# A change to a kernel

A Trainium2 kernel in raw Bass. Each change is traced through the code before it is run; then its result is given, and at the end why.

## The inputs

From the reference program:

~~~python
kernel_name = 'mk_gnn_ffn_d1_gnn_r32_0107b0'
~~~

The reference program's inputs, by name, type and shape:

~~~text
x: float32 [625, 256]
src: int32 [20000]
dst: int32 [20000]
L0_gnn_W0: float32 [512, 256]
L0_gnn_b0: float32 [256]
L0_gnn_W1: float32 [512, 256]
L0_gnn_b1: float32 [256]
L0_gnn_W2: float32 [512, 256]
L0_gnn_b2: float32 [256]
L0_gnn_Wf: float32 [1024, 256]
L0_gnn_bf: float32 [256]
L0_ffn_Wg: float32 [256, 8]
L0_ffn_bg: float32 [8]
L0_ffn_W1: float32 [8, 256, 512]
L0_ffn_b1: float32 [8, 512]
L0_ffn_W2: float32 [8, 512, 256]
L0_ffn_b2: float32 [8, 256]
~~~

## The kernel

This version passes the check below. Parts that the changes do not touch are left out, as marked.

~~~python
import concourse.bass as bass
from concourse import mybir
from contextlib import ExitStack
import numpy as np
NODES = 625
EDGES = 20000
D = 256
LEVELS = 3
EXPERTS = 8
HID = 512
EPS = 1e-5
P = 128
NT = -(-NODES // P)
NPAD = NT * P
LAST = NODES - (NT - 1) * P
KC = D // P
HC = HID // P
EP = 125
ET = EDGES // EP
EH = 2
EQ = ET // EH
assert EP * ET == EDGES and EQ * EH == ET and EQ <= P
CT = 5
CHUNKS = ET // CT
UNROLL = 4
TURNS = CHUNKS // UNROLL
WD = 48
AW = NPAD + WD
MAX_PASSES = -(-NODES // WD)
KEY = 1024
EXACT = 4096
COVER = EXACT // (CT * EP)
SEGMENTS = 4
MAX_TILES = (2 * NODES + EXPERTS * (P - 1)) // P
MIN_TILES = -(-2 * NODES // P)
AHEAD = 3
SLOT_TILES = MAX_TILES + AHEAD
def build(nc, x, src, dst, W, B, Wf, bf, Wg, bg, W1, b1, W2, b2, out):
    f32, f32r = mybir.dt.float32, mybir.dt.float32r
    bf16, i32, i16, u32 = mybir.dt.bfloat16, mybir.dt.int32, mybir.dt.int16, mybir.dt.uint32
    ALU = mybir.AluOpType
    ACT = mybir.ActivationFunctionType
    AX = mybir.AxisListType
    ds = bass.ds
    ys_dram = nc.dram_tensor("ys_rows", [MAX_TILES * P, D], f32, kind="Internal").ap()
    ctx = ExitStack()
    with ctx:
        def sb(name, shape, dt, scope=ctx):
            return scope.enter_context(nc.sbuf_tensor(name, shape, dt))
        def sem(name):
            return ctx.enter_context(nc.semaphore(name))
# ... lines 52 to 55 left out
        x_sb = sb("x_sb", [P, NT, D], f32)
        x1_sb = sb("x1_sb", [P, NT, D], f32)
        ident = sb("ident", [P, P], f32)
        ones_rowf = sb("ones_rowf", [1, P], f32)
        ones_sq = sb("ones_sq", [P, P], f32r)
        ones_bf = sb("ones_bf", [P, P], bf16)
        tri_bf = sb("tri_bf", [P, P], bf16)
# ... lines 63 to 65 left out
        rstd = sb("rstd", [P, NT], f32)
        var_eps = sb("var_eps", [P, NT], f32)
        newton = sb("newton", [P, NT], f32)
        iota_lo = sb("iota_lo", [P, P], i16)
        gnn = ExitStack()
        w_stage = sb("w_stage", [P, 3, KC, D], f32, gnn)
        w_hi = sb("w_hi", [P, 2, KC, 3 * D], f32r, gnn)
        w_lo = sb("w_lo", [P, 2, KC, 3 * D], f32r, gnn)
        b_rows = sb("b_rows", [LEVELS + 1, D], f32, gnn)
        b_hi = sb("b_hi", [LEVELS + 1, D], f32r, gnn)
        b_lo = sb("b_lo", [LEVELS + 1, D], f32r, gnn)
        row_pick = sb("row_pick", [LEVELS + 1, LEVELS + 1, P], f32r, gnn)
        a_f = sb("a_f", [P, NT, AW], f32, gnn)
        a_hi = sb("a_hi", [P, NT, AW], f32r, gnn)
        rdeg = sb("rdeg", [P, NPAD], f32, gnn)
        dg_f = sb("dg_f", [P, NT, P], f32, gnn)
        dg_hi = sb("dg_hi", [P, NT, P], f32r, gnn)
        ht_f = sb("ht_f", [P, KC, NPAD], f32, gnn)
        ht_hi = sb("ht_hi", [P, KC, NPAD], f32r, gnn)
        ht_lo = sb("ht_lo", [P, KC, NPAD], f32r, gnn)
# ... lines 86 to 92 left out
        lo_nat = sb("lo_nat", [EQ, EH, EP], i32, gnn)
        edge_nat = sb("edge_nat", [EQ, 2, EH, EP], f32, gnn)
        edge_key = sb("edge_key", [EP, ET], f32, gnn)
        edge_rel = sb("edge_rel", [EP, 2, ET], f32, gnn)
        edge_turn = sb("edge_turn", [EP, 2, UNROLL * CT], f32, gnn)
        span = sb("span", [CHUNKS, 2], f32, gnn)
        span_diag = sb("span_diag", [CHUNKS, 2, CHUNKS], f32, gnn)
        span_bc = sb("span_bc", [P, 2, CHUNKS], f32, gnn)
# ... lines 101 to 104 left out
        covers = sb("covers", [CHUNKS, CHUNKS], f32, gnn)
        cover_row = sb("cover_row", [1, 2], f32, gnn)
        meta = sb("meta", [1, 2], f32, gnn)
        meta_i = sb("meta_i", [1, 2], i32, gnn)
        base_i = sb("base_i", [1, CHUNKS], i32, gnn)
        iota_key = sb("iota_key", [P, NT, WD], i16, gnn)
        hot_lo = sb("hot_lo", [EP, UNROLL * CT, P], bf16, gnn)
        hot_key = sb("hot_key", [EP, UNROLL * CT, NT, WD], bf16, gnn)
        gnn.close()
        ffn = ExitStack()
        b1_bc = sb("b1_bc", [P, EXPERTS, HID], f32, ffn)
# ... lines 116 to 128 left out
        both = sb("both", [P, NT, EXPERTS], f32, ffn)
# ... lines 130 to 154 left out
        bank = [ctx.enter_context(nc.psum_tensor(f"bank{i}", [P, 512], f32)) for i in range(2)]
        cnt_ps = ctx.enter_context(nc.psum_tensor("cnt_ps", [P, 1024], f32))
        bank += [cnt_ps[:, 0:512], cnt_ps[:, 512:1024]]
        bank += [ctx.enter_context(nc.psum_tensor("bank4", [P, 512], f32))]
        g_ps = [ctx.enter_context(nc.psum_tensor(f"g_ps{i}", [P, 512], f32)) for i in range(3)]
        def g_tile(t):
            return g_ps[t // 2][:, (t % 2) * D:(t % 2) * D + D]
# ... lines 162 to 164 left out
        small_in = sem("small_in")
# ... lines 166 to 168 left out
        consts = sem("consts")
        x_zeroed = sem("x_zeroed")
        pool_chain = sem("pool_chain")
        w_split = sem("w_split")
        b_split = sem("b_split")
        ffn_consts = sem("ffn_consts")
        vec = sem("vec")
        edge_nat_done = sem("edge_nat_done")
        span_ready = sem("span_ready")
        span_ps = sem("span_ps")
        covers_ready = sem("covers_ready")
# ... lines 180 to 182 left out
        base_ready = sem("base_ready")
        a_zeroed = sem("a_zeroed")
        window_moved = sem("window_moved")
        pass_begun = sem("pass_begun")
# ... lines 187 to 189 left out
        xn_t_done = sem("xn_t_done")
        ht_hi_done = sem("ht_hi_done")
        ht_f_done = sem("ht_f_done")
        ht_ready = sem("ht_ready")
        turn_ready = sem("turn_ready")
        hot_chunk = sem("hot_chunk")
        chunk_free = sem("chunk_free")
        chunk_done = sem("chunk_done")
        a_written = sem("a_written")
        pane_free = sem("pane_free")
        a_complete = sem("a_complete")
        cnt_done = sem("cnt_done")
        dg_done = sem("dg_done")
# ... lines 203 to 233 left out
        HALVES = [(0, 3 * P), (3 * P, NPAD)]
        Z_OUT = [(h, c) for h in range(2) for c in range(KC)]
        def ys_bank(l, t):
            return (4, 2, 3)[t % 3] if l == 0 else (4, 0)[t % 2]
        SEG_TILES = [[0, 1], [2, 3], [4], []]
        def gather_ps():
            return bank[0][:, 0:D].rearrange("p (k s) -> p k s", k=KC)
        def passes(eng):
            return eng.value_load(meta_i[0:1, 0:1], min_val=1, max_val=MAX_PASSES)
        def window_start(eng, c):
            return eng.value_load(base_i[0:1, ds(c, 1)], min_val=0, max_val=NPAD)
        @block.sync
        def _(sp):
# ... lines 247 to 249 left out
            sp.wait_ge(x_zeroed, 1)
            sp.dma_start(x_sb[:, 0:NT - 1, :], x_rows).then_inc(x_in, 16)
            sp.dma_start(x_sb[0:LAST, NT - 1, :], x[(NT - 1) * P:NODES, :]).then_inc(x_in, 16)
            for i, b in enumerate(B + [bf]):
                sp.dma_start(b_rows[i:i + 1, :], b.unsqueeze(0)).then_inc(small_in, 16)
            for l in range(LEVELS + 1):
                if l:
                    sp.wait_ge(w_split, l)
# ... lines 258 to 287 left out
        def _(pool):
            n = [0]
            def chain(ins):
                n[0] += 1
                ins.then_inc(pool_chain, 1)
                pool.wait_ge(pool_chain, n[0])
            pool.memset(x_sb[:, NT - 1, :], 0.0).then_inc(x_zeroed, 1)
            chain(pool.memset(ident[:], 0.0))
            pool.affine_select(out=ident[:], in_=ident[:], compare_op=ALU.not_equal, fill=1.0, base=0,
                               pattern=[[-1, P]], channel_multiplier=1).then_inc(consts, 1)
            pool.iota(iota_lo[:], pattern=[[1, P]], base=0, channel_multiplier=0,
                      allow_small_or_imprecise_dtypes=True).then_inc(consts, 1)
            pool.iota(iota_key[:], pattern=[[KEY, NT], [1, WD]], base=0, channel_multiplier=0,
                      allow_small_or_imprecise_dtypes=True).then_inc(consts, 1)
            pool.iota(steps[:], pattern=[[WD, MAX_PASSES]], base=0, channel_multiplier=0,
                      allow_small_or_imprecise_dtypes=True).then_inc(consts, 1)
            pool.memset(ones_rowf[:], 1.0).then_inc(consts, 1)
            pool.memset(ones_sq[:].bitcast(f32), 1.0).then_inc(consts, 1)
            pool.memset(ones_bf[:], 1.0).then_inc(consts, 1)
            chain(pool.memset(tri_bf[:], 0.0))
            pool.affine_select(out=tri_bf[:], in_=tri_bf[:], compare_op=ALU.is_ge, fill=1.0, base=0,
                               pattern=[[-1, P]], channel_multiplier=1).then_inc(consts, 1)
            pool.memset(a_f[:], 0.0).then_inc(a_zeroed, 1)
            pool.memset(a_hi[:].bitcast(f32), 0.0).then_inc(a_zeroed, 1)
            pool.wait_ge(consts, 1)
            pool.tensor_copy(row_pick[:], ident[0:LEVELS + 1, 0:LEVELS + 1].unsqueeze(2)
                             .broadcast_to((LEVELS + 1, LEVELS + 1, P))).then_inc(b_split, 1)
            pool.wait_ge(small_in, 16 * (LEVELS + 1))
            chain(pool.tensor_copy(b_hi[:], b_rows[:]))
            pool.tensor_tensor(b_lo[:], b_rows[:], b_hi[:].bitcast(f32), ALU.subtract).then_inc(b_split, 1)
            def split_weights(l):
                r = l % 2
                pool.wait_ge(w_in[l], 32 if l < LEVELS else 16)
                if l >= 2:
                    pool.wait_ge(z_done if l - 2 < LEVELS else g_done, 4 * (l - 1))
                parts = [(2, w_stage[:, 2, :, :])]
                if l < LEVELS:
                    chain(pool.tensor_tensor(w_stage[:, 0, :, :], w_stage[:, 0, :, :], w_stage[:, 1, :, :], ALU.subtract))
                    parts = [(0, w_stage[:, 1, :, :]), (1, w_stage[:, 0, :, :]), (2, w_stage[:, 2, :, :])]
                for i, part in parts:
                    pool.tensor_copy(w_hi[:, r, :, i * D:(i + 1) * D], part).then_inc(pool_chain, 1)
                    n[0] += 1
                pool.wait_ge(pool_chain, n[0])
                for i, part in parts:
                    pool.tensor_tensor(w_lo[:, r, :, i * D:(i + 1) * D], part,
                                       w_hi[:, r, :, i * D:(i + 1) * D].bitcast(f32), ALU.subtract)\
                        .then_inc(pool_chain, 1)
                    n[0] += 1
                pool.wait_ge(pool_chain, n[0])
                pool.sem_inc(w_split, 1)
            for l in range(LEVELS + 1):
                split_weights(l)
            pool.wait_ge(x1_ready, NT)
            pool.iota(iota_e[:], pattern=[[0, NT], [1, EXPERTS]], base=0, channel_multiplier=0,
                      allow_small_or_imprecise_dtypes=True).then_inc(ffn_consts, 1)
            pool.iota(node_id[:], pattern=[[P, NT]], base=0, channel_multiplier=1,
# ... lines 344 to 362 left out
        def _(act):
            act.wait_ge(var_ready, 1)
            act.activation(std[:], var_eps[:], ACT.Sqrt).then_inc(std_ready, 1)
            for i, (h, c) in enumerate(Z_OUT):
                act.wait_ge(ht_f_done, i + 1)
                a, b = HALVES[h]
                act.copy(ht_hi[:, c, a:b], ht_f[:, c, a:b]).then_inc(ht_hi_done, 1)
            def ys_upper(l, t):
                n = l * NT + t
                act.wait_ge(ys_done, n + 1)
                act.copy(ys_hi[:, t, :], bank[ys_bank(l, t)][:, :]).then_inc(ys_hi_done, 1)
            def write_turn(turn, g):
                for c in range(UNROLL):
                    pane = bank[c % 2][:, 0:NT * WD].rearrange("p (n w) -> p n w", n=NT)
                    start = window_start(act, g * UNROLL + c)
                    act.wait_ge(chunk_done, turn * UNROLL + (c + 1))
                    act.copy(a_f[:, :, ds(start, WD)], pane).then_inc(a_written, 1)
                    act.wait_ge(pane_free, turn * UNROLL + (c + 2))
                    act.copy(a_hi[:, :, ds(start, WD)], pane).then_inc(pane_free, 1)
            act.wait_ge(a_zeroed, 2)
            act.wait_ge(base_ready, 1)
            act.sem_inc(a_written, 1)
            act.sem_inc(pane_free, 2)
            for i in range(SEGMENTS):
                with act.Fori(i * TURNS // SEGMENTS, (i + 1) * TURNS // SEGMENTS) as g:
                    write_turn(g, g)
                if i:
                    for t in SEG_TILES[i - 1]:
                        ys_upper(0, t)
            n_passes = passes(act)
            with act.If(n_passes > 1):
                with act.Fori(1, n_passes) as v:
                    act.wait_ge(base_ready, v + 1)
                    act.sem_inc(pass_begun, 1)
                    with act.Fori(0, TURNS) as g:
                        write_turn(v * TURNS + g, g)
            act.drain().then_inc(a_complete, 1)
            for l in range(LEVELS):
                if l:
                    for t in range(NT):
                        ys_upper(l, t)
                for i, (h, c) in enumerate(Z_OUT):
                    act.wait_ge(ht_f_done, 4 * (l + 1) + i + 1)
                    a, b = HALVES[h]
                    act.copy(ht_hi[:, c, a:b], ht_f[:, c, a:b]).then_inc(ht_hi_done, 1)
            act.wait_ge(var_ready, 2)
# ... lines 409 to 426 left out
        def _(dve):
            n = [0]
            def chain(ins):
                n[0] += 1
                ins.then_inc(vec, 1)
                dve.wait_ge(vec, n[0])
            def layer_norm_stats(tile_of, round_):
                for t in range(NT):
                    last = dve.bn_stats(stats[:, t, :], tile_of(t))
                chain(last)
                for t in range(NT):
                    last = dve.bn_aggr(mv[:, t, :], stats[:, t, :])
                chain(last)
                dve.tensor_scalar(var_eps[:], mv[:, :, 1], EPS, None, ALU.add).then_inc(var_ready, 1)
                dve.wait_ge(std_ready, round_)
                chain(dve.reciprocal(rstd[:], std[:]))
                chain(dve.tensor_tensor(newton[:], rstd[:], rstd[:], ALU.mult))
                chain(dve.tensor_tensor(newton[:], newton[:], var_eps[:], ALU.mult))
                chain(dve.tensor_scalar(newton[:], newton[:], -0.5, 1.5, ALU.mult, ALU.add))
                chain(dve.tensor_tensor(rstd[:], rstd[:], newton[:], ALU.mult))
# ... lines 447 to 467 left out
            def set_windows():
                dve.tensor_tensor(edge_rel[:, 1, :].rearrange("p (c i) -> p c i", i=CT),
                                  edge_key[:].rearrange("p (c i) -> p c i", i=CT),
                                  span_bc[0:EP, 0, :].unsqueeze(2).broadcast_to((EP, CHUNKS, CT)), ALU.subtract)
                dve.tensor_copy(base_i[:], span_bc[0:1, 0, :]).then_inc(base_ready, 1)
            chain(dve.tensor_tensor(width[:], span_bc[0:1, 1, :], span_bc[0:1, 0, :], ALU.subtract))
            chain(dve.tensor_reduce(widest[:], width[:], AX.X, ALU.max))
            dve.wait_ge(consts, 4)
            chain(dve.tensor_scalar(needed[:], steps[:], widest[:], None, ALU.is_le))
            chain(dve.tensor_reduce(meta[:, 0:1], needed[:], AX.X, ALU.add))
            chain(dve.tensor_scalar(covers[:], span_bc[0:CHUNKS, 0, :], span[:, 1:2], None, ALU.is_le))
            dve.scalar_tensor_tensor(covers[:], span_bc[0:CHUNKS, 0, :], span[:, 0:1], covers[:],
                                     ALU.is_ge, ALU.mult).then_inc(covers_ready, 1)
            dve.wait_ge(covers_ps, 1)
            chain(dve.tensor_reduce(cover_row[:, 0:1], bank[1][0:1, 128:128 + CHUNKS], AX.X, ALU.max))
            chain(dve.tensor_scalar(meta[:, 1:2], cover_row[:, 0:1], float(COVER), None, ALU.is_gt))
            chain(dve.tensor_copy(meta_i[:], meta[:]))
            set_windows()
            dve.wait_ge(x_in, 32)
            layer_norm_stats(lambda t: x_sb[:, t, :], 1)
            for t in range(NT):
                dve.tensor_scalar(xn[:, t, :], x_sb[:, t, :], mv[:, t, 0:1], rstd[:, t:t + 1],
                                  ALU.subtract, ALU.mult).then_inc(xn_ready, 1)
            def ht_lower(i):
                h, c = Z_OUT[i % 4]
                a, b = HALVES[h]
                dve.wait_ge(ht_hi_done, i + 1)
                dve.tensor_tensor(ht_lo[:, c, a:b], ht_f[:, c, a:b], ht_hi[:, c, a:b].bitcast(f32),
                                  ALU.subtract).then_inc(ht_ready, 1)
            def ys_lower(l, t):
                k = l * NT + t
                dve.wait_ge(ys_hi_done, k + 1)
                dve.tensor_tensor(ys_lo[:, t, :], bank[ys_bank(l, t)][:, :], ys_hi[:, t, :].bitcast(f32),
                                  ALU.subtract).then_inc(ys_ready, 1)
            for i, (h, c) in enumerate(Z_OUT):
                dve.wait_ge(xn_t_done, i + 1)
                a, b = HALVES[h]
                dve.tensor_copy(ht_f[:, c, a:b], bank[i][:, 0:b - a]).then_inc(ht_f_done, 1)
            for i in range(4):
                ht_lower(i)
            def hot_turn(turn, g):
                dve.tensor_copy(edge_turn[:], edge_rel[:, :, ds(g * (UNROLL * CT), UNROLL * CT)])\
                    .then_inc(turn_ready, 1)
                dve.wait_ge(turn_ready, turn + 1)
                for c in range(UNROLL):
                    dve.wait_ge(chunk_free, turn * UNROLL + (c + 1))
                    for i in range(c * CT, (c + 1) * CT):
                        dve.tensor_scalar(hot_lo[:, i, :], iota_lo[0:EP, :], edge_turn[:, 0, i:i + 1], None,
                                          ALU.is_equal)
                        last = dve.tensor_scalar(hot_key[:, i, :, :], iota_key[0:EP], edge_turn[:, 1, i:i + 1],
                                                 None, ALU.is_equal)
                    last.then_inc(hot_chunk, 1)
                dve.wait_ge(hot_chunk, turn * UNROLL + UNROLL)
            dve.wait_ge(base_ready, 1)
            dve.wait_ge(edge_col_done, 2)
            for i in range(SEGMENTS):
                with dve.Fori(i * TURNS // SEGMENTS, (i + 1) * TURNS // SEGMENTS) as g:
                    hot_turn(g, g)
                if i:
                    for t in SEG_TILES[i - 1]:
                        ys_lower(0, t)
            n_passes = passes(dve)
            with dve.If(n_passes > 1):
                with dve.Fori(1, n_passes) as v:
                    dve.wait_ge(a_written, v * CHUNKS + 1)
                    dve.tensor_scalar(span_bc[:, 0, :], span_bc[:, 0, :], float(WD), float(NPAD),
                                      ALU.add, ALU.min).then_inc(window_moved, 1)
                    dve.wait_ge(window_moved, v)
                    set_windows()
                    dve.wait_ge(base_ready, v + 1)
                    dve.sem_inc(pass_begun, 1)
                    with dve.Fori(0, TURNS) as g:
                        hot_turn(v * TURNS + g, g)
            dve.wait_ge(cnt_done, 1)
            cnt = cnt_ps[:, 0:NPAD]
            dve.tensor_tensor(dg_f[:], cnt.rearrange("p (t m) -> p t m", t=NT),
                              ident[:].unsqueeze(1).broadcast_to((P, NT, P)), ALU.mult).then_inc(dg_done, 1)
# ... lines 545 to 548 left out
            for l in range(LEVELS):
# ... lines 550 to 552 left out
                for i, (h, c) in enumerate(Z_OUT):
                    a, b = HALVES[h]
                    dve.wait_ge(z_done, 4 * l + i + 1)
                    dve.scalar_tensor_tensor(ht_f[:, c, a:b], bank[i][:, 0:b - a], 0.0, rdeg[:, a:b],
                                             ALU.max, ALU.mult).then_inc(ht_f_done, 1)
                    ht_lower(4 * (l + 1) + i)
            dve.wait_ge(g_done, 1)
            for t in range(NT):
                dve.tensor_tensor(x1_sb[:, t, :], g_tile(t), x_sb[:, t, :], ALU.add).then_inc(x1_ready, 1)
# ... lines 562 to 660 left out
        def _(pe):
            def exact3(out_, lhs, rhs, first, last):
                (lh, ll), (rh, rl) = lhs, rhs
                pe.matmul(out_, lh, rh, start=first, stop=False, skip_group_check=True)
                pe.matmul(out_, lh, rl, start=False, stop=False, skip_group_check=True)
                return pe.matmul(out_, ll, rh, start=False, stop=last, skip_group_check=True)
# ... lines 667 to 681 left out
            for i, (h, c) in enumerate(Z_OUT):
                a, b = HALVES[h]
                if i == 0:
                    pe.wait_ge(edge_col_done, 2)
                if i == 1:
                    pe.wait_ge(base_ready, 1)
                for t in range(a // P, b // P):
                    pe.wait_ge(xn_ready, t + 1)
                    last = pe.transpose(bank[i][:, t * P - a:(t + 1) * P - a], xn[:, t, c * P:(c + 1) * P], ident[:])
                last.then_inc(xn_t_done, 1)
            def ys_product(l, t):
                r, cols, o = l % 2, slice(t * P, (t + 1) * P), bank[ys_bank(l, t)]
                for k in range(KC):
                    exact3(o[:, :], (ht_hi[:, k, cols], ht_lo[:, k, cols]),
                           (w_hi[:, r, k, 0:2 * D], w_lo[:, r, k, 0:2 * D]), k == 0, False)
                pe.matmul(o[:, D:2 * D], row_pick[:, l, :], b_hi[:], start=False, stop=False,
                          skip_group_check=True)
                pe.matmul(o[:, D:2 * D], row_pick[:, l, :], b_lo[:], start=False, stop=True,
                          skip_group_check=True).then_inc(ys_done, 1)
            def g_product(l, t):
                r, cols = l % 2, slice(t * P, (t + 1) * P)
                for k in range(KC):
                    last = exact3(g_tile(t), (ht_hi[:, k, cols], ht_lo[:, k, cols]),
                                  (w_hi[:, r, k, 2 * D:], w_lo[:, r, k, 2 * D:]), False,
                                  l == LEVELS and k == KC - 1)
                return last
            pe.wait_ge(b_split, 2)
            for t in range(NT):
                pe.matmul(g_tile(t), row_pick[:, LEVELS, :], b_hi[:], start=t % 2 == 0, stop=False,
                          skip_group_check=True)
                pe.matmul(g_tile(t), row_pick[:, LEVELS, :], b_lo[:], start=False, stop=False,
                          skip_group_check=True)
            def sum_turn(turn, g):
                for c in range(UNROLL):
                    pane = bank[c % 2][:, 0:NT * WD]
                    start = window_start(pe, g * UNROLL + c)
                    pe.wait_ge(pane_free, turn * UNROLL + (c + 1))
                    pe.wait_ge(hot_chunk, turn * UNROLL + (c + 1))
                    for i in range(c * CT, (c + 1) * CT):
                        last = pe.matmul(pane, hot_lo[:, i, :], hot_key[:, i, :, :].rearrange("p n w -> p (n w)"),
                                         start=i == c * CT, stop=False, skip_group_check=True)
                    last.then_inc(chunk_free, 1)
                    pe.wait_ge(a_written, turn * UNROLL + (c + 1))
                    pe.matmul(pane, ident[:], a_f[:, :, ds(start, WD)], start=False, stop=True,
                              skip_group_check=True).then_inc(chunk_done, 1)
            pe.wait_ge(consts, 8)
            pe.wait_ge(base_ready, 1)
            pe.wait_ge(a_zeroed, 2)
            pe.wait_ge(ht_f_done, 4)
            pe.sem_inc(chunk_free, UNROLL)
            for i in range(SEGMENTS):
                with pe.Fori(i * TURNS // SEGMENTS, (i + 1) * TURNS // SEGMENTS) as g:
                    sum_turn(g, g)
                if i == 0:
                    pe.wait_ge(w_split, 1)
                    pe.wait_ge(ht_ready, 4)
                for t in SEG_TILES[i]:
                    if t >= 3:
                        pe.wait_ge(ys_ready, t - 2)
                    ys_product(0, t)
            n_passes = passes(pe)
            with pe.If(n_passes > 1):
                with pe.Fori(1, n_passes) as v:
                    pe.wait_ge(base_ready, v + 1)
                    pe.sem_inc(pass_begun, 1)
                    with pe.Fori(0, TURNS) as g:
                        sum_turn(v * TURNS + g, g)
            large = pe.value_load(meta_i[0:1, 1:2], min_val=0, max_val=1)
            pe.wait_ge(a_complete, 1)
            pe.wait_ge(ys_ready, NT)
            parts = [slice(0, 512), slice(512, NPAD)]
            def degrees(ones, a_t):
                for cols in parts:
                    for u in range(NT):
                        last = pe.matmul(cnt_ps[:, cols], ones, a_t[:, u, cols], start=u == 0, stop=u == NT - 1,
                                         skip_group_check=True)
                last.then_inc(cnt_done, 1)
            with pe.If(large > 0):
                degrees(ones_sq[:].bitcast(f32), a_f)
            with pe.Else():
                degrees(ones_sq[:], a_hi)
            for l in range(LEVELS):
# ... lines 764 to 772 left out
                def z_sums(y_parts, a_t, dg_t):
                    for i, (h, c) in enumerate(Z_OUT):
                        a, b = HALVES[h]
                        o = bank[i]
                        m = slice(c * P, (c + 1) * P)
                        ms = slice(D + c * P, D + (c + 1) * P)
                        for u in range(NT):
                            if i == 0:
                                pe.wait_ge(ys_ready, l * NT + (u + 1 if l == 0 else max(u + 1, NT - 1)))
                            for y in y_parts:
                                pe.matmul(o[:, 0:b - a], y[:, u, m], a_t[:, u, a:b], start=u == 0 and y is y_parts[0],
                                          stop=False, skip_group_check=True)
                        if l == 0 and i == 0:
                            pe.wait_ge(dg_done, 3)
                        for j in range(a // P, b // P):
                            for y in y_parts:
                                last = pe.matmul(o[:, j * P - a:(j + 1) * P - a], y[:, j, ms], dg_t[:, j, :],
                                                 start=False, stop=j == b // P - 1 and y is y_parts[-1],
                                                 skip_group_check=True)
                        last.then_inc(z_done, 1)
                with pe.If(large > 0):
                    z_sums([ys_hi[:].bitcast(f32), ys_lo[:].bitcast(f32)], a_f, dg_f)
                with pe.Else():
                    z_sums([ys_hi, ys_lo], a_hi, dg_hi)
# ... lines 797 to 858 left out
_INS = ["x", "src", "dst"] + [f"L0_gnn_{n}" for n in ("W0", "b0", "W1", "b1", "W2", "b2", "Wf", "bf")] \
    + [f"L0_ffn_{n}" for n in ("Wg", "bg", "W1", "b1", "W2", "b2")]
def kernel(**inputs):
# ... lines 862 to 865 left out
    for name in _INS:
        a = np.ascontiguousarray(inputs[name])
        arrays[f"in_{name}"] = a
        ap[name] = nc.dram_tensor(f"in_{name}", a.shape, mybir.dt.from_np(a.dtype), kind="ExternalInput").ap()
    out = nc.dram_tensor("out_rows", (NODES, D), mybir.dt.float32, kind="ExternalOutput").ap()
# ... lines 871 to 877 left out
~~~

## The check

Each version is built for the chip and then run in the instruction-level simulator with its race detector on. The run must end, and the outputs must be finite and agree with the reference within bounds. A version can fail by a data race, a semaphore race, a deadlock, NaN or inf, wrong values, a read of memory that it has not written, or a refusal by the build. The simulator fills memory that was never written with NaN and refuses most reads of bytes that still belong to an earlier tile. The race detector takes semaphore waits and drains, with what follows from them, as order. Queue order serves between TensorE's matmuls and transposes, except in the row-tile case below; on another engine it does not order a compute instruction's write after an earlier compute instruction's read, whatever the distance. It also counts as data races, when nothing orders them, two engines on one PSUM bank and 32-partition quadrant, reads included; two matmuls from different row tiles of one tiling mode into one bank and quadrant; and two Pool instructions in which different Q7 cores both read or both write the same 16 partitions, the cores being counted from each operand's start partition. A wait on an engine's compute instruction covers its earlier compute instructions. Most reads of SBUF or PSUM bytes last written under another tensor's name are refused, padding included.

## Change 1, to the kernel above

~~~diff
--- before.py
+++ after.py
@@ -20,17 +20,19 @@
 EH = 2
 EQ = ET // EH
 assert EP * ET == EDGES and EQ * EH == ET and EQ <= P
-CT = 5
+CT = 4
 CHUNKS = ET // CT
 UNROLL = 4
 TURNS = CHUNKS // UNROLL
-WD = 48
+WD = 36
 AW = NPAD + WD
 MAX_PASSES = -(-NODES // WD)
+LOW = 32
+BR = LOW + LEVELS + 1
 KEY = 1024
 EXACT = 4096
 COVER = EXACT // (CT * EP)
-SEGMENTS = 4
+SEGMENTS = [0, 2, 5, 8, TURNS]
 MAX_TILES = (2 * NODES + EXPERTS * (P - 1)) // P
 MIN_TILES = -(-2 * NODES // P)
 AHEAD = 3
@@ -56,6 +58,7 @@
         x_sb = sb("x_sb", [P, NT, D], f32)
         x1_sb = sb("x1_sb", [P, NT, D], f32)
         ident = sb("ident", [P, P], f32)
+        ident_r = sb("ident_r", [P, P], f32r)
         ones_rowf = sb("ones_rowf", [1, P], f32)
         ones_sq = sb("ones_sq", [P, P], f32r)
         ones_bf = sb("ones_bf", [P, P], bf16)
@@ -66,15 +69,14 @@
         rstd = sb("rstd", [P, NT], f32)
         var_eps = sb("var_eps", [P, NT], f32)
         newton = sb("newton", [P, NT], f32)
-        iota_lo = sb("iota_lo", [P, P], i16)
+        iota_lo = sb("iota_lo", [P, P, CT], i16)
         gnn = ExitStack()
         w_stage = sb("w_stage", [P, 3, KC, D], f32, gnn)
         w_hi = sb("w_hi", [P, 2, KC, 3 * D], f32r, gnn)
         w_lo = sb("w_lo", [P, 2, KC, 3 * D], f32r, gnn)
-        b_rows = sb("b_rows", [LEVELS + 1, D], f32, gnn)
-        b_hi = sb("b_hi", [LEVELS + 1, D], f32r, gnn)
-        b_lo = sb("b_lo", [LEVELS + 1, D], f32r, gnn)
-        row_pick = sb("row_pick", [LEVELS + 1, LEVELS + 1, P], f32r, gnn)
+        b_rows = sb("b_rows", [BR, D], f32, gnn)
+        b_split = sb("b_split", [BR, D], f32r, gnn)
+        row_pick = sb("row_pick", [BR, LEVELS + 1, P], f32r, gnn)
         a_f = sb("a_f", [P, NT, AW], f32, gnn)
         a_hi = sb("a_hi", [P, NT, AW], f32r, gnn)
         rdeg = sb("rdeg", [P, NPAD], f32, gnn)
@@ -93,8 +95,8 @@
         lo_nat = sb("lo_nat", [EQ, EH, EP], i32, gnn)
         edge_nat = sb("edge_nat", [EQ, 2, EH, EP], f32, gnn)
         edge_key = sb("edge_key", [EP, ET], f32, gnn)
-        edge_rel = sb("edge_rel", [EP, 2, ET], f32, gnn)
-        edge_turn = sb("edge_turn", [EP, 2, UNROLL * CT], f32, gnn)
+        edge_rel = sb("edge_rel", [EP, 2, ET], i16, gnn)
+        edge_turn = sb("edge_turn", [EP, 2, UNROLL * CT], i16, gnn)
         span = sb("span", [CHUNKS, 2], f32, gnn)
         span_diag = sb("span_diag", [CHUNKS, 2, CHUNKS], f32, gnn)
         span_bc = sb("span_bc", [P, 2, CHUNKS], f32, gnn)
@@ -107,9 +109,9 @@
         meta = sb("meta", [1, 2], f32, gnn)
         meta_i = sb("meta_i", [1, 2], i32, gnn)
         base_i = sb("base_i", [1, CHUNKS], i32, gnn)
-        iota_key = sb("iota_key", [P, NT, WD], i16, gnn)
-        hot_lo = sb("hot_lo", [EP, UNROLL * CT, P], bf16, gnn)
-        hot_key = sb("hot_key", [EP, UNROLL * CT, NT, WD], bf16, gnn)
+        iota_key = sb("iota_key", [P, NT * WD, CT], i16, gnn)
+        hot_lo = sb("hot_lo", [EP, UNROLL, P, CT], bf16, gnn)
+        hot_key = sb("hot_key", [EP, UNROLL, NT * WD, CT], bf16, gnn)
         gnn.close()
         ffn = ExitStack()
         b1_bc = sb("b1_bc", [P, EXPERTS, HID], f32, ffn)
@@ -170,7 +172,8 @@
         x_zeroed = sem("x_zeroed")
         pool_chain = sem("pool_chain")
         w_split = sem("w_split")
-        b_split = sem("b_split")
+        b_zeroed = sem("b_zeroed")
+        b_ready = sem("b_ready")
         ffn_consts = sem("ffn_consts")
         vec = sem("vec")
         edge_nat_done = sem("edge_nat_done")
@@ -196,7 +199,7 @@
         chunk_free = sem("chunk_free")
         chunk_done = sem("chunk_done")
         a_written = sem("a_written")
-        pane_free = sem("pane_free")
+        meta_ready = sem("meta_ready")
         a_complete = sem("a_complete")
         cnt_done = sem("cnt_done")
         dg_done = sem("dg_done")
@@ -238,8 +241,12 @@
         SEG_TILES = [[0, 1], [2, 3], [4], []]
         def gather_ps():
             return bank[0][:, 0:D].rearrange("p (k s) -> p k s", k=KC)
-        def passes(eng):
-            return eng.value_load(meta_i[0:1, 0:1], min_val=1, max_val=MAX_PASSES)
+        def pane(c):
+            return bank[c % 2][:, 0:NT * WD].rearrange("p (n w) -> p n w", n=NT)
+        def pass_end(eng):
+            return eng.value_load(meta_i[0:1, 0:1], min_val=2, max_val=MAX_PASSES + 1)
+        def general(eng):
+            return eng.value_load(meta_i[0:1, 1:2], min_val=0, max_val=1)
         def window_start(eng, c):
             return eng.value_load(base_i[0:1, ds(c, 1)], min_val=0, max_val=NPAD)
         @block.sync
@@ -250,8 +257,10 @@
             sp.wait_ge(x_zeroed, 1)
             sp.dma_start(x_sb[:, 0:NT - 1, :], x_rows).then_inc(x_in, 16)
             sp.dma_start(x_sb[0:LAST, NT - 1, :], x[(NT - 1) * P:NODES, :]).then_inc(x_in, 16)
+            sp.wait_ge(b_zeroed, 1)
             for i, b in enumerate(B + [bf]):
-                sp.dma_start(b_rows[i:i + 1, :], b.unsqueeze(0)).then_inc(small_in, 16)
+                for row in (i, LOW + i):
+                    sp.dma_start(b_rows[row:row + 1, :], b.unsqueeze(0)).then_inc(small_in, 16)
             for l in range(LEVELS + 1):
                 if l:
                     sp.wait_ge(w_split, l)
@@ -292,29 +301,35 @@
                 ins.then_inc(pool_chain, 1)
                 pool.wait_ge(pool_chain, n[0])
             pool.memset(x_sb[:, NT - 1, :], 0.0).then_inc(x_zeroed, 1)
+            pool.memset(b_rows[:], 0.0).then_inc(b_zeroed, 1)
             chain(pool.memset(ident[:], 0.0))
             pool.affine_select(out=ident[:], in_=ident[:], compare_op=ALU.not_equal, fill=1.0, base=0,
                                pattern=[[-1, P]], channel_multiplier=1).then_inc(consts, 1)
-            pool.iota(iota_lo[:], pattern=[[1, P]], base=0, channel_multiplier=0,
+            pool.iota(iota_lo[:], pattern=[[1, P], [0, CT]], base=0, channel_multiplier=0,
                       allow_small_or_imprecise_dtypes=True).then_inc(consts, 1)
-            pool.iota(iota_key[:], pattern=[[KEY, NT], [1, WD]], base=0, channel_multiplier=0,
+            pool.iota(iota_key[:].rearrange("p (n w) i -> p n w i", n=NT),
+                      pattern=[[KEY, NT], [1, WD], [0, CT]], base=0, channel_multiplier=0,
                       allow_small_or_imprecise_dtypes=True).then_inc(consts, 1)
             pool.iota(steps[:], pattern=[[WD, MAX_PASSES]], base=0, channel_multiplier=0,
                       allow_small_or_imprecise_dtypes=True).then_inc(consts, 1)
             pool.memset(ones_rowf[:], 1.0).then_inc(consts, 1)
             pool.memset(ones_sq[:].bitcast(f32), 1.0).then_inc(consts, 1)
             pool.memset(ones_bf[:], 1.0).then_inc(consts, 1)
+            pool.wait_ge(consts, 1)
+            pool.tensor_copy(ident_r[:], ident[:]).then_inc(consts, 1)
             chain(pool.memset(tri_bf[:], 0.0))
             pool.affine_select(out=tri_bf[:], in_=tri_bf[:], compare_op=ALU.is_ge, fill=1.0, base=0,
                                pattern=[[-1, P]], channel_multiplier=1).then_inc(consts, 1)
-            pool.memset(a_f[:], 0.0).then_inc(a_zeroed, 1)
             pool.memset(a_hi[:].bitcast(f32), 0.0).then_inc(a_zeroed, 1)
             pool.wait_ge(consts, 1)
-            pool.tensor_copy(row_pick[:], ident[0:LEVELS + 1, 0:LEVELS + 1].unsqueeze(2)
-                             .broadcast_to((LEVELS + 1, LEVELS + 1, P))).then_inc(b_split, 1)
-            pool.wait_ge(small_in, 16 * (LEVELS + 1))
-            chain(pool.tensor_copy(b_hi[:], b_rows[:]))
-            pool.tensor_tensor(b_lo[:], b_rows[:], b_hi[:].bitcast(f32), ALU.subtract).then_inc(b_split, 1)
+            pool.tensor_tensor(row_pick[:], ident[0:BR, 0:LEVELS + 1].unsqueeze(2).broadcast_to((BR, LEVELS + 1, P)),
+                               ident[0:BR, LOW:LOW + LEVELS + 1].unsqueeze(2).broadcast_to((BR, LEVELS + 1, P)),
+                               ALU.add).then_inc(b_ready, 1)
+            pool.wait_ge(small_in, 16 * 2 * (LEVELS + 1))
+            chain(pool.tensor_copy(b_split[:], b_rows[:]))
+            pool.tensor_tensor(b_split[LOW:, :], b_rows[LOW:, :], b_split[LOW:, :].bitcast(f32), ALU.subtract)\
+                .then_inc(b_ready, 1)
+            pool.wait_ge(b_ready, 2)
             def split_weights(l):
                 r = l % 2
                 pool.wait_ge(w_in[l], 32 if l < LEVELS else 16)
@@ -337,6 +352,8 @@
                 pool.sem_inc(w_split, 1)
             for l in range(LEVELS + 1):
                 split_weights(l)
+                if l == 0:
+                    pool.memset(a_f[:], 0.0).then_inc(a_zeroed, 1)
             pool.wait_ge(x1_ready, NT)
             pool.iota(iota_e[:], pattern=[[0, NT], [1, EXPERTS]], base=0, channel_multiplier=0,
                       allow_small_or_imprecise_dtypes=True).then_inc(ffn_consts, 1)
@@ -364,45 +381,43 @@
             act.wait_ge(var_ready, 1)
             act.activation(std[:], var_eps[:], ACT.Sqrt).then_inc(std_ready, 1)
             for i, (h, c) in enumerate(Z_OUT):
-                act.wait_ge(ht_f_done, i + 1)
+                act.wait_ge(xn_t_done, i + 1)
                 a, b = HALVES[h]
-                act.copy(ht_hi[:, c, a:b], ht_f[:, c, a:b]).then_inc(ht_hi_done, 1)
+                act.copy(ht_hi[:, c, a:b], bank[i][:, 0:b - a]).then_inc(ht_hi_done, 1)
             def ys_upper(l, t):
                 n = l * NT + t
                 act.wait_ge(ys_done, n + 1)
                 act.copy(ys_hi[:, t, :], bank[ys_bank(l, t)][:, :]).then_inc(ys_hi_done, 1)
-            def write_turn(turn, g):
+            def write_turn(matrix, turn, g):
                 for c in range(UNROLL):
-                    pane = bank[c % 2][:, 0:NT * WD].rearrange("p (n w) -> p n w", n=NT)
                     start = window_start(act, g * UNROLL + c)
                     act.wait_ge(chunk_done, turn * UNROLL + (c + 1))
-                    act.copy(a_f[:, :, ds(start, WD)], pane).then_inc(a_written, 1)
-                    act.wait_ge(pane_free, turn * UNROLL + (c + 2))
-                    act.copy(a_hi[:, :, ds(start, WD)], pane).then_inc(pane_free, 1)
-            act.wait_ge(a_zeroed, 2)
+                    act.wait_ge(a_written, turn * UNROLL + (c + 2))
+                    act.copy(matrix[:, :, ds(start, WD)], pane(c)).then_inc(a_written, 1)
+            act.wait_ge(a_zeroed, 1)
             act.wait_ge(base_ready, 1)
-            act.sem_inc(a_written, 1)
-            act.sem_inc(pane_free, 2)
-            for i in range(SEGMENTS):
-                with act.Fori(i * TURNS // SEGMENTS, (i + 1) * TURNS // SEGMENTS) as g:
-                    write_turn(g, g)
+            act.sem_inc(a_written, 2)
+            for i in range(len(SEGMENTS) - 1):
+                with act.Fori(SEGMENTS[i], SEGMENTS[i + 1]) as g:
+                    write_turn(a_hi, g, g)
                 if i:
                     for t in SEG_TILES[i - 1]:
                         ys_upper(0, t)
-            n_passes = passes(act)
-            with act.If(n_passes > 1):
-                with act.Fori(1, n_passes) as v:
+            act.wait_ge(meta_ready, 1)
+            with act.If(general(act) > 0):
+                act.wait_ge(a_zeroed, 2)
+                with act.Fori(1, pass_end(act)) as v:
                     act.wait_ge(base_ready, v + 1)
                     act.sem_inc(pass_begun, 1)
                     with act.Fori(0, TURNS) as g:
-                        write_turn(v * TURNS + g, g)
+                        write_turn(a_f, v * TURNS + g, g)
             act.drain().then_inc(a_complete, 1)
             for l in range(LEVELS):
                 if l:
                     for t in range(NT):
                         ys_upper(l, t)
                 for i, (h, c) in enumerate(Z_OUT):
-                    act.wait_ge(ht_f_done, 4 * (l + 1) + i + 1)
+                    act.wait_ge(ht_f_done, 4 * l + i + 1)
                     a, b = HALVES[h]
                     act.copy(ht_hi[:, c, a:b], ht_f[:, c, a:b]).then_inc(ht_hi_done, 1)
             act.wait_ge(var_ready, 2)
@@ -470,29 +485,31 @@
                                   edge_key[:].rearrange("p (c i) -> p c i", i=CT),
                                   span_bc[0:EP, 0, :].unsqueeze(2).broadcast_to((EP, CHUNKS, CT)), ALU.subtract)
                 dve.tensor_copy(base_i[:], span_bc[0:1, 0, :]).then_inc(base_ready, 1)
+            set_windows()
+            chain(dve.tensor_scalar(covers[:], span_bc[0:CHUNKS, 0, :], span[:, 1:2], None, ALU.is_le))
+            dve.scalar_tensor_tensor(covers[:], span_bc[0:CHUNKS, 0, :], span[:, 0:1], covers[:],
+                                     ALU.is_ge, ALU.mult).then_inc(covers_ready, 1)
             chain(dve.tensor_tensor(width[:], span_bc[0:1, 1, :], span_bc[0:1, 0, :], ALU.subtract))
             chain(dve.tensor_reduce(widest[:], width[:], AX.X, ALU.max))
             dve.wait_ge(consts, 4)
             chain(dve.tensor_scalar(needed[:], steps[:], widest[:], None, ALU.is_le))
             chain(dve.tensor_reduce(meta[:, 0:1], needed[:], AX.X, ALU.add))
-            chain(dve.tensor_scalar(covers[:], span_bc[0:CHUNKS, 0, :], span[:, 1:2], None, ALU.is_le))
-            dve.scalar_tensor_tensor(covers[:], span_bc[0:CHUNKS, 0, :], span[:, 0:1], covers[:],
-                                     ALU.is_ge, ALU.mult).then_inc(covers_ready, 1)
             dve.wait_ge(covers_ps, 1)
             chain(dve.tensor_reduce(cover_row[:, 0:1], bank[1][0:1, 128:128 + CHUNKS], AX.X, ALU.max))
-            chain(dve.tensor_scalar(meta[:, 1:2], cover_row[:, 0:1], float(COVER), None, ALU.is_gt))
-            chain(dve.tensor_copy(meta_i[:], meta[:]))
-            set_windows()
+            chain(dve.tensor_scalar(cover_row[:, 1:2], cover_row[:, 0:1], float(COVER), None, ALU.is_gt))
+            chain(dve.scalar_tensor_tensor(meta[:, 1:2], meta[:, 0:1], 1.0, cover_row[:, 1:2], ALU.is_gt, ALU.max))
+            chain(dve.tensor_scalar(meta[:, 0:1], meta[:, 0:1], 1.0, None, ALU.add))
+            dve.tensor_copy(meta_i[:], meta[:]).then_inc(meta_ready, 1)
             dve.wait_ge(x_in, 32)
             layer_norm_stats(lambda t: x_sb[:, t, :], 1)
             for t in range(NT):
                 dve.tensor_scalar(xn[:, t, :], x_sb[:, t, :], mv[:, t, 0:1], rstd[:, t:t + 1],
                                   ALU.subtract, ALU.mult).then_inc(xn_ready, 1)
-            def ht_lower(i):
+            def ht_lower(i, upper_of):
                 h, c = Z_OUT[i % 4]
                 a, b = HALVES[h]
                 dve.wait_ge(ht_hi_done, i + 1)
-                dve.tensor_tensor(ht_lo[:, c, a:b], ht_f[:, c, a:b], ht_hi[:, c, a:b].bitcast(f32),
+                dve.tensor_tensor(ht_lo[:, c, a:b], upper_of, ht_hi[:, c, a:b].bitcast(f32),
                                   ALU.subtract).then_inc(ht_ready, 1)
             def ys_lower(l, t):
                 k = l * NT + t
@@ -500,44 +517,44 @@
                 dve.tensor_tensor(ys_lo[:, t, :], bank[ys_bank(l, t)][:, :], ys_hi[:, t, :].bitcast(f32),
                                   ALU.subtract).then_inc(ys_ready, 1)
             for i, (h, c) in enumerate(Z_OUT):
-                dve.wait_ge(xn_t_done, i + 1)
                 a, b = HALVES[h]
-                dve.tensor_copy(ht_f[:, c, a:b], bank[i][:, 0:b - a]).then_inc(ht_f_done, 1)
-            for i in range(4):
-                ht_lower(i)
+                ht_lower(i, bank[i][:, 0:b - a])
             def hot_turn(turn, g):
                 dve.tensor_copy(edge_turn[:], edge_rel[:, :, ds(g * (UNROLL * CT), UNROLL * CT)])\
                     .then_inc(turn_ready, 1)
                 dve.wait_ge(turn_ready, turn + 1)
-                for c in range(UNROLL):
-                    dve.wait_ge(chunk_free, turn * UNROLL + (c + 1))
-                    for i in range(c * CT, (c + 1) * CT):
-                        dve.tensor_scalar(hot_lo[:, i, :], iota_lo[0:EP, :], edge_turn[:, 0, i:i + 1], None,
-                                          ALU.is_equal)
-                        last = dve.tensor_scalar(hot_key[:, i, :, :], iota_key[0:EP], edge_turn[:, 1, i:i + 1],
-                                                 None, ALU.is_equal)
-                    last.then_inc(hot_chunk, 1)
+                for c in range(0, UNROLL, 2):
+                    dve.wait_ge(chunk_free, turn * UNROLL + (c + 2))
+                    pair = edge_turn[:, :, c * CT:(c + 2) * CT].rearrange("p a (c i) -> p a c i", i=CT)
+                    dve.tensor_tensor(hot_lo[:, c:c + 2, :, :],
+                                      iota_lo[0:EP].unsqueeze(1).broadcast_to((EP, 2, P, CT)),
+                                      pair[:, 0].unsqueeze(2).broadcast_to((EP, 2, P, CT)), ALU.is_equal)
+                    dve.tensor_tensor(hot_key[:, c:c + 2, :, :],
+                                      iota_key[0:EP].unsqueeze(1).broadcast_to((EP, 2, NT * WD, CT)),
+                                      pair[:, 1].unsqueeze(2).broadcast_to((EP, 2, NT * WD, CT)), ALU.is_equal)\
+                        .then_inc(hot_chunk, 2)
                 dve.wait_ge(hot_chunk, turn * UNROLL + UNROLL)
             dve.wait_ge(base_ready, 1)
             dve.wait_ge(edge_col_done, 2)
-            for i in range(SEGMENTS):
-                with dve.Fori(i * TURNS // SEGMENTS, (i + 1) * TURNS // SEGMENTS) as g:
+            for i in range(len(SEGMENTS) - 1):
+                with dve.Fori(SEGMENTS[i], SEGMENTS[i + 1]) as g:
                     hot_turn(g, g)
                 if i:
                     for t in SEG_TILES[i - 1]:
                         ys_lower(0, t)
-            n_passes = passes(dve)
-            with dve.If(n_passes > 1):
-                with dve.Fori(1, n_passes) as v:
-                    dve.wait_ge(a_written, v * CHUNKS + 1)
-                    dve.tensor_scalar(span_bc[:, 0, :], span_bc[:, 0, :], float(WD), float(NPAD),
-                                      ALU.add, ALU.min).then_inc(window_moved, 1)
-                    dve.wait_ge(window_moved, v)
+            dve.wait_ge(meta_ready, 1)
+            with dve.If(general(dve) > 0):
+                with dve.Fori(1, pass_end(dve)) as v:
+                    dve.wait_ge(a_written, v * CHUNKS + 2)
+                    dve.sem_inc(pass_begun, 1)
                     set_windows()
                     dve.wait_ge(base_ready, v + 1)
                     dve.sem_inc(pass_begun, 1)
                     with dve.Fori(0, TURNS) as g:
                         hot_turn(v * TURNS + g, g)
+                    dve.tensor_scalar(span_bc[:, 0, :], span_bc[:, 0, :], float(WD), float(NPAD),
+                                      ALU.add, ALU.min).then_inc(window_moved, 1)
+                    dve.wait_ge(window_moved, v)
             dve.wait_ge(cnt_done, 1)
             cnt = cnt_ps[:, 0:NPAD]
             dve.tensor_tensor(dg_f[:], cnt.rearrange("p (t m) -> p t m", t=NT),
@@ -555,7 +572,7 @@
                     dve.wait_ge(z_done, 4 * l + i + 1)
                     dve.scalar_tensor_tensor(ht_f[:, c, a:b], bank[i][:, 0:b - a], 0.0, rdeg[:, a:b],
                                              ALU.max, ALU.mult).then_inc(ht_f_done, 1)
-                    ht_lower(4 * (l + 1) + i)
+                    ht_lower(4 * (l + 1) + i, ht_f[:, c, a:b])
             dve.wait_ge(g_done, 1)
             for t in range(NT):
                 dve.tensor_tensor(x1_sb[:, t, :], g_tile(t), x_sb[:, t, :], ALU.add).then_inc(x1_ready, 1)
@@ -684,7 +701,7 @@
                 if i == 0:
                     pe.wait_ge(edge_col_done, 2)
                 if i == 1:
-                    pe.wait_ge(base_ready, 1)
+                    pe.wait_ge(meta_ready, 1)
                 for t in range(a // P, b // P):
                     pe.wait_ge(xn_ready, t + 1)
                     last = pe.transpose(bank[i][:, t * P - a:(t + 1) * P - a], xn[:, t, c * P:(c + 1) * P], ident[:])
@@ -694,9 +711,7 @@
                 for k in range(KC):
                     exact3(o[:, :], (ht_hi[:, k, cols], ht_lo[:, k, cols]),
                            (w_hi[:, r, k, 0:2 * D], w_lo[:, r, k, 0:2 * D]), k == 0, False)
-                pe.matmul(o[:, D:2 * D], row_pick[:, l, :], b_hi[:], start=False, stop=False,
-                          skip_group_check=True)
-                pe.matmul(o[:, D:2 * D], row_pick[:, l, :], b_lo[:], start=False, stop=True,
+                pe.matmul(o[:, D:2 * D], row_pick[:, l, :], b_split[:], start=False, stop=True,
                           skip_group_check=True).then_inc(ys_done, 1)
             def g_product(l, t):
                 r, cols = l % 2, slice(t * P, (t + 1) * P)
@@ -705,48 +720,44 @@
                                   (w_hi[:, r, k, 2 * D:], w_lo[:, r, k, 2 * D:]), False,
                                   l == LEVELS and k == KC - 1)
                 return last
-            pe.wait_ge(b_split, 2)
-            for t in range(NT):
-                pe.matmul(g_tile(t), row_pick[:, LEVELS, :], b_hi[:], start=t % 2 == 0, stop=False,
+            pe.wait_ge(b_ready, 2)
+            for t in range(NT):
+                pe.matmul(g_tile(t), row_pick[:, LEVELS, :], b_split[:], start=t % 2 == 0, stop=False,
                           skip_group_check=True)
-                pe.matmul(g_tile(t), row_pick[:, LEVELS, :], b_lo[:], start=False, stop=False,
-                          skip_group_check=True)
-            def sum_turn(turn, g):
+            def sum_turn(eye, matrix, turn, g):
                 for c in range(UNROLL):
-                    pane = bank[c % 2][:, 0:NT * WD]
                     start = window_start(pe, g * UNROLL + c)
-                    pe.wait_ge(pane_free, turn * UNROLL + (c + 1))
+                    pe.wait_ge(a_written, turn * UNROLL + (c + 1))
                     pe.wait_ge(hot_chunk, turn * UNROLL + (c + 1))
-                    for i in range(c * CT, (c + 1) * CT):
-                        last = pe.matmul(pane, hot_lo[:, i, :], hot_key[:, i, :, :].rearrange("p n w -> p (n w)"),
-                                         start=i == c * CT, stop=False, skip_group_check=True)
+                    for i in range(CT):
+                        last = pe.matmul(bank[c % 2][:, 0:NT * WD], hot_lo[:, c, :, i], hot_key[:, c, :, i],
+                                         start=i == 0, stop=False, skip_group_check=True)
                     last.then_inc(chunk_free, 1)
-                    pe.wait_ge(a_written, turn * UNROLL + (c + 1))
-                    pe.matmul(pane, ident[:], a_f[:, :, ds(start, WD)], start=False, stop=True,
+                    pe.wait_ge(a_written, turn * UNROLL + (c + 2))
+                    pe.matmul(pane(c), eye, matrix[:, :, ds(start, WD)], start=False, stop=True,
                               skip_group_check=True).then_inc(chunk_done, 1)
-            pe.wait_ge(consts, 8)
+            pe.wait_ge(consts, 9)
             pe.wait_ge(base_ready, 1)
-            pe.wait_ge(a_zeroed, 2)
-            pe.wait_ge(ht_f_done, 4)
+            pe.wait_ge(a_zeroed, 1)
+            pe.wait_ge(ht_ready, 4)
             pe.sem_inc(chunk_free, UNROLL)
-            for i in range(SEGMENTS):
-                with pe.Fori(i * TURNS // SEGMENTS, (i + 1) * TURNS // SEGMENTS) as g:
-                    sum_turn(g, g)
+            for i in range(len(SEGMENTS) - 1):
+                with pe.Fori(SEGMENTS[i], SEGMENTS[i + 1]) as g:
+                    sum_turn(ident_r[:], a_hi, g, g)
                 if i == 0:
                     pe.wait_ge(w_split, 1)
-                    pe.wait_ge(ht_ready, 4)
                 for t in SEG_TILES[i]:
                     if t >= 3:
                         pe.wait_ge(ys_ready, t - 2)
                     ys_product(0, t)
-            n_passes = passes(pe)
-            with pe.If(n_passes > 1):
-                with pe.Fori(1, n_passes) as v:
+            is_general = general(pe)
+            with pe.If(is_general > 0):
+                pe.wait_ge(a_zeroed, 2)
+                with pe.Fori(1, pass_end(pe)) as v:
                     pe.wait_ge(base_ready, v + 1)
                     pe.sem_inc(pass_begun, 1)
                     with pe.Fori(0, TURNS) as g:
-                        sum_turn(v * TURNS + g, g)
-            large = pe.value_load(meta_i[0:1, 1:2], min_val=0, max_val=1)
+                        sum_turn(ident[:], a_f, v * TURNS + g, g)
             pe.wait_ge(a_complete, 1)
             pe.wait_ge(ys_ready, NT)
             parts = [slice(0, 512), slice(512, NPAD)]
@@ -756,7 +767,7 @@
                         last = pe.matmul(cnt_ps[:, cols], ones, a_t[:, u, cols], start=u == 0, stop=u == NT - 1,
                                          skip_group_check=True)
                 last.then_inc(cnt_done, 1)
-            with pe.If(large > 0):
+            with pe.If(is_general > 0):
                 degrees(ones_sq[:].bitcast(f32), a_f)
             with pe.Else():
                 degrees(ones_sq[:], a_hi)
@@ -790,7 +801,7 @@
                                                  start=False, stop=j == b // P - 1 and y is y_parts[-1],
                                                  skip_group_check=True)
                         last.then_inc(z_done, 1)
-                with pe.If(large > 0):
+                with pe.If(is_general > 0):
                     z_sums([ys_hi[:].bitcast(f32), ys_lo[:].bitcast(f32)], a_f, dg_f)
                 with pe.Else():
                     z_sums([ys_hi, ys_lo], a_hi, dg_hi)
~~~

### Trace

1. Hunks in order.
 - Constants: CT 4, CHUNKS 160/4 = 40, TURNS 10, WD 36, AW 676, MAX_PASSES 18, BR 36, `SEGMENTS = [0, 2, 5, 8, TURNS]`, COVER 4096//500 = 8.
 - Tensors: `ident_r`, wider `iota_lo` and `iota_key`, `b_split` for `b_hi`/`b_lo`, i16 `edge_rel`/`edge_turn`, one-hots with CT innermost.
 - Semaphores: `b_zeroed`, `b_ready`, `meta_ready` in; `pane_free` and the old `b_split` out.
 - Sync: each bias goes to rows i and 32+i.
 - Pool: `b_rows` memset, `ident_r`, new `row_pick`, `a_f` zeroed later.
 - ACT: `ht_hi` straight from PSUM, one matrix copy per chunk.
 - DVE: early `set_windows`, new `meta`, paired `tensor_tensor` one-hots, reordered pass loop.
 - PE: one bias matmul, `sum_turn` with an identity and a matrix, `is_general`.

2. Space. Scoped: hot_key 9600 to 5760, hot_lo 5120 to 4096, three bias tensors 3072 to 2048, edge_rel 1280 to 640, a_f and a_hi each −240; iota_key +960 and small CHUNKS growth. The scope shrinks. The outer scope grows by 512 (`ident_r`) and 768 (`iota_lo`), 1280 bytes, which also shifts the ffn scope. Its total is left out and cannot be formed. Some of the waits guarding ffn tensors that reuse gnn bytes are left out too.

3. Biases. Pool zeroes 36 rows of `b_rows`; sync waits `b_zeroed` 1, then issues 4×2 DMAs of 16 each, 128 in all. Pool waits 16*2*4 = 128, so every DMA has landed. `b_split` is copied whole under `chain`. The subtract then starts at partition 32: does another Q7 core touch those partitions? Counted from the operand start, core 0 takes 32–35 where core 2 copied them. The `chain` wait separates them, and `pool.wait_ge(b_ready, 2)` separates what follows.
 `row_pick[r, l, :]` is 1 at r = l and r = 32+l, zero elsewhere. Rows 4–31 of `b_split` are finite zeros, so the product is hi + lo. K = 36 starts at row 0; nothing starts at another row tile. PE waits `b_ready` 2.

4. `consts`: ident 1, iota_lo 2, iota_key 3, steps 4, ones_rowf 5, ones_sq 6, ones_bf 7, ident_r 8, tri_bf 9. DVE's wait of 4 still names the iotas and steps. PE now waits 9. Left-out waits up to 7 keep their meaning. `ident_r` reads `ident` after `wait_ge(consts, 1)`.

5. `base_ready` now rises before DVE reads bank 1 for `cover_row`. Could PE transpose into bank 1 too soon? Transpose i == 1 now does `pe.wait_ge(meta_ready, 1)`, and `meta_ready` is posted after the `cover_row` reduce. That closes it. No cycle appears: `meta_i` needs `covers_ps`, whose input `covers_ready` DVE posts first.
 `meta`: passes counted, flag = max(passes > 1, cover > 8), then passes + 1; each step is chained. ACT and DVE wait `meta_ready` before `value_load`; PE waited at i == 1.

6. `ht` start. PE transposes into banks 0–3, `xn_t_done` i+1; ACT copies bank i to `ht_hi`; DVE waits `ht_hi_done` i+1, then reads bank i. Both engines read one bank, but the wait orders them. DVE has one PSUM input, which is legal. PE waits `ht_ready` 4 before `sum_turn` rewrites banks 0 and 1, and before `ys_product` uses 2 and 3.
 `ht_f_done` loses four increments; ACT now waits 4*l+i+1, matching l = 0, i = 0 at 1. `ht_hi_done` and `ht_ready` keep their totals. Whether a left-out line counts `ht_f_done` cannot be seen.

7. One-hots. Chunk slots: PE gives 4 to `chunk_free`. Turn 0, c = 0 waits 2; c = 2 waits 4. Turn 1, c = 0 waits 6, meaning chunks 0 and 1 were consumed. Turn 9, c = 2 waits 40, meaning 36 chunks, through slots 2 and 3 of turn 8. `hot_chunk` rises by 2; PE's waits of 1 and 2 are both met only by the pair's instruction or later. The hot_lo write precedes it on DVE, covered. The Trainium skill lists compute increments as 1; the passing code adds 2 and 4 through `sem_inc`, though not on an engine instruction, so a small doubt stays.
 Operands have three free dims: (2, 128, 4) and (2, 180, 4). The Trainium skill's page on DVE scalar operands gives `tensor_tensor` three 3-D patterns, and partitions are a separate channel count, so they fit.
 i16: keys reach at most about 4×1024+624, exact in fp32. Later windows give at least n·1024−640, which never meets tile n−1's 0–35.
 `edge_turn` is rewritten only after `hot_chunk` reaches turn*4+4.

8. Panes. ACT starts `a_written` at 2. For chunk k PE waits k+1 before rewriting bank k%2: the copies through k−2 are done. Before the identity matmul it waits k+2: copy k−1 is in the matrix. ACT waits `chunk_done` k+1 and its own k+2, then copies. k = 0: 1 and 2, the 2 met at the start. k = 39: 40 and 41. ACT's copy of chunk k−1 may run while PE fills the other bank; banks differ. So the removed `pane_free` is fully replaced.
 `start=i == 0` clears only that bank; later products accumulate in [P,180], well inside 512. Strided hot operands put 125 rows on partitions; ident_r and a_hi are both f32r, with counts bounded by EXACT.

9. Zeroing. `a_hi` gives `a_zeroed` 1, `a_f` 2. ACT and PE wait 1 for `a_hi`, and 2 inside the general branch. `a_f` is read elsewhere only under `is_general`. Pool reaches the memset after split 0, with no wait on PE for l = 0.

10. General passes. `Fori(1, passes+1)`: v = 1 reuses the original windows into `a_f`. DVE waits a_written 42 = 2+40, so every `base_i` load of pass 0 is finished. `edge_rel` reads ended by `turn_ready`. `set_windows` makes `base_ready` 2, for which ACT and PE wait. `span_bc` moves after that, and DVE waits `window_moved` v before the next read. Chunk numbers continue at 40, so all counts hold. `pass_begun` rises once more per pass; no printed line waits on it. The clamp at 640 gives 640+36 = 676 = AW.

11. Segments: 2, 3, 3, 2 turns with tiles [0,1], [2,3], [4]. Tile 3 waits `ys_ready` 1, produced after ACT's and DVE's segment 1, which need only PE's segment 1. No cycle. After the loops, `a_complete` and `ys_ready` 5 protect banks 2 and 3 for `degrees`, and with `pe.wait_ge(dg_done, 3)` they protect banks 0–3 for `z_sums` at l = 0.

12. No printed line yields a fault. The riskiest new access is PE's reuse of bank 0/1 beside ACT's single copy, closed by `pe.wait_ge(a_written, turn * UNROLL + (c + 1))`. Next is the earlier `base_ready`, closed by the move to `meta_ready`. Residual doubt lies in left-out waits, the ffn scope and the increment of 2. The forecast is a pass.

Verdict before the run: it passes the check (chance of passing: 77 in 100).

### Result

The version passed the check.

## Why change 1 passed

A near version failed with a data race:

~~~text
RaceCondition: Serialization hazard (Pool instruction with Q7 core 0 reading SBUF partitions 32-47 then Pool instruction with Q7 core 2 reading SBUF partitions 32-47): the earlier instruction is Pool instruction #22 and engine Pool is only synchronized with Pool instructions through #21 when the current instruction issues; two Q7 cores both reading, or both writing, the same 16 SBUF partitions at the same time can corrupt data and hang the Pool engine (seen on trn2 hardware). Make the Pool engine wait for the earlier instruction's completion before it issues the current one.
Earlier instruction:
[cut]
~~~

From that version to this one:

~~~diff
--- before.py
+++ after.py
@@ -330,4 +330,5 @@
             pool.tensor_tensor(b_split[LOW:, :], b_rows[LOW:, :], b_split[LOW:, :].bitcast(f32), ALU.subtract)\
                 .then_inc(b_ready, 1)
+            pool.wait_ge(b_ready, 2)
             def split_weights(l):
                 r = l % 2
~~~

The weakest place is the new Pool subtract `pool.tensor_tensor(b_split[LOW:, :], b_rows[LOW:, :], b_split[LOW:, :].bitcast(f32), ALU.subtract)`. Its operands start at partition 32. Q7 cores are counted from the operand's start, so core 0 handles partitions 32 to 35 there. In an instruction that starts at partition 0, core 2 handles them.

Two neighbours matter. Before it, `chain(pool.tensor_copy(b_split[:], b_rows[:]))` waits for the copy to complete. After it comes `split_weights(0)`, whose `w_stage` subtract and `w_hi` copies run over all partitions from 0, so core 2 reads 32 to 47. The added `pool.wait_ge(b_ready, 2)` holds Pool until the subtract is done: one increment comes from `row_pick`, the second from the subtract.

The near version differs only by lacking that wait. Its message fits: core 0 reading partitions 32-47, then core 2 reading the same, with Pool synchronized only through #21 when #22 is the earlier one. Instruction #22 is likely the subtract and the later one likely the first `w_stage` subtract; the message is cut before it names them. `pool.wait_ge(w_in[l], 32 if l < LEVELS else 16)` stands between them but waits on weight DMAs, not on Pool. The rule comes from the check and the message.

On a chip. No chip run of this version is shown, and a pass in the simulator leaves that open.

The trace in hindsight. The forecast was right. Step 3 decided it: it counted cores from the operand start and named both closers, `chain` before and `pool.wait_ge(b_ready, 2)` after, though not the following `w_stage` instruction.

Step 12 ranks the pane reuse as riskiest; that closes too, but the near version's run points to step 3.

Recounted: CHUNKS 40, TURNS 10, COVER 8, BR 36, 128 for `small_in`, `ident_r` 8 and `tri_bf` 9 in `consts`, a_written 42 at v = 1, `chunk_free` 40 at the last pair. 

The pass settles for the checker the doubts on space, the increment of 2 by a compute instruction, and left-out users of `ht_f_done`. Steps 2 and 4 leaned on left-out lines. The general branch may be not run.

To carry over. When a Pool instruction is changed to start at a partition other than 0, map its Q7 cores from that start and look for a completion wait against the Pool instructions on both sides, even where they share only partitions and no tensor.
